# A change to a kernel

A Trainium2 kernel in raw Bass. Each change is traced through the code before it is run; then its result is given, and at the end why.

## The inputs

From the reference program:

~~~python
kernel_name = 'mk_xattn_ffn_d1_seqx_r8_75fbd6'
~~~

The reference program's inputs, by name, type and shape:

~~~text
x: float32 [2, 512, 128]
ctx_1024: float32 [2, 154, 128]
L0_xattn_ln_m_g: float32 [128]
L0_xattn_ln_m_b: float32 [128]
L0_xattn_ln_l_g: float32 [128]
L0_xattn_ln_l_b: float32 [128]
L0_xattn_Wq: float32 [128, 1024]
L0_xattn_Wkv: float32 [128, 2048]
L0_xattn_Wout: float32 [1024, 128]
L0_ffn_Wg: float32 [128, 8]
L0_ffn_W1: float32 [8, 128, 256]
L0_ffn_b1: float32 [8, 256]
L0_ffn_W2: float32 [8, 256, 128]
L0_ffn_b2: float32 [8, 128]
~~~

## The kernel

This version passes the check below. Parts that the changes do not touch are left out, as marked.

~~~python
from contextlib import ExitStack
import concourse.bass as bass
from concourse import mybir
F32 = mybir.dt.float32
F32R = mybir.dt.float32r
ALU = mybir.AluOpType
ACT = mybir.ActivationFunctionType
AX = mybir.AxisListType
P = 128
B, N, D = 2, 512, 128
M = 154
H, HD = 16, 64
PAIRS = H // 2
STEPS = PAIRS * B
J = N + M
QT = N // P
KT = 6
KP = J // KT
KW = 4 * KP
KR = J - KW
CT = 2
CP = M // CT
E, HID, TOPK = 8, 256, 2
HC = HID // P
EPS = 1e-5
SCALE = HD ** -0.5
UNITS = 6
TURN = 64
RING = 12
# ... lines 30 to 43 stand in the diff
def v_count(n, half):
    return n * 2 + half + 1
def xattn_moe(nc, x, ctx_in, g_m, b_m, g_l, b_l, wq, wkv, wout, wg, w1, b1, w2, b2, out):
    with ExitStack() as stack:
        def sb(name, shape, dt=F32):
            return stack.enter_context(nc.sbuf_tensor(name, shape, dt))
        def ps(name, shape):
            return stack.enter_context(nc.psum_tensor(name, shape, F32))
        def sem(name):
            return stack.enter_context(nc.semaphore(name))
        x_tok = sb("x_tok", [P, B, QT, D])
        acc = x_tok
        ctx_tok = sb("ctx_tok", [CP, B, CT, D])
# ... lines 57 to 62 stand in the diff
        ones_r = sb("ones_r", [P, KP], F32R)
        earlier = sb("earlier", [P, E, E])
        half_power = sb("half_power", [P, QT + CT])
        stats = sb("stats", [P, B, QT + CT, 6])
        moments = sb("moments", [P, B, QT + CT, 2])
        var_eps = sb("var_eps", [P, B, QT + CT])
        rstd = sb("rstd", [P, B, QT + CT])
        normed = sb("normed", [P, B, QT + CT, D])
        kv_t = sb("kv_t", [P, B, J])
# ... lines 72 to 79 stand in the diff
        q_pair = sb("q_pair", [P, QKB, 2, N], F32R)
# ... lines 81 to 87 stand in the diff
        recips = sb("recips", [P, 2, N])
        o_t = sb("o_t", [P, B, PAIRS, N])
        wout_sb = sb("wout_sb", [P, PAIRS, D])
# ... lines 91 to 111 left out
        sc = ps("sc", [P, 2, 2, N])
        mx = ps("mx", [P, 2, N])
        xo = ps("xo", [P, 2, N])
        pj = xo[:, 0, :]
        o_ps = xo[:, 1, :]
        x1_ps = [mx[:, 0, :], o_ps]
        logits_ps = [mx[:, 1, :], o_ps]
        hid_ps = sc[:, :, :, :].rearrange("p a b n -> p (a b) n")
        x_in = [sem(f"x_in{b}") for b in range(B)]
        ctx_loaded = sem("ctx_loaded")
        rows_loaded = sem("rows_loaded")
        wqk_loaded = [sem(f"wqk_loaded{i}") for i in range(2)]
        wv_loaded = sem("wv_loaded")
        w1_loaded = [sem(f"w1_loaded{i}") for i in range(2)]
# ... lines 126 to 131 stand in the diff
        setup_p = sem("setup_p")
        setup_v = sem("setup_v")
        var_ready = sem("var_ready")
        rstd_ready = sem("rstd_ready")
        normed_ready = sem("normed_ready")
        normed1_ready = sem("normed1_ready")
        norm_turned = sem("norm_turned")
        kv_ready = sem("kv_ready")
        ctx_gained = sem("ctx_gained")
# ... lines 141 to 146 stand in the diff
        wqk0_split = sem("wqk0_split")
        wv0_hi_ready = sem("wv0_hi_ready")
        wv0_split = sem("wv0_split")
        wv_hi_ready = sem("wv_hi_ready")
        wv_split = sem("wv_split")
        q_ready = sem("q_ready")
        k_ready = sem("k_ready")
        v_ready = sem("v_ready")
        q_hi_done = sem("q_hi_done")
        q_lo_done = sem("q_lo_done")
        k_hi_done = sem("k_hi_done")
        k_lo_done = sem("k_lo_done")
        v_copied = sem("v_copied")
        mx_ready = sem("mx_ready")
        max_done = sem("max_done")
        neg_ready = sem("neg_ready")
        neg_turned = sem("neg_turned")
        row_done = sem("row_done")
# ... lines 165 to 172 left out
        o_norm = sem("o_norm")
# ... lines 174 to 198 left out
        def y_ps(g, t):
            return sc[:, 0, 0, :] if g == B * E - 1 and t >= 2 else mx[:, g % 2, :]
        def k_cols(part):
            return slice(KW, J) if part else slice(0, KW)
        def k_width(part):
# ... lines 204 to 215 stand in the diff
                elif j > 1:
                    sp.wait_ge(wv_split, j - 1)
                sp.dma_start(wv_raw[:, :], wkv_two[:, PAIRS // 2 + j]).then_inc(wv_loaded, 16)
            def load_qk(pair):
                if pair == 2:
                    sp.wait_ge(wqk0_split, 1)
                elif pair > 2:
                    sp.wait_ge(wqk_split, pair - 2)
                sp.dma_start(wqk_raw[:, pair % 2, 0], wq_pair[:, pair]).then_inc(wqk_loaded[pair % 2], 16)
                sp.dma_start(wqk_raw[:, pair % 2, 1], wkv_pair[:, pair]).then_inc(wqk_loaded[pair % 2], 16)
            def load_w1(e):
                if e >= 2:
                    sp.wait_ge(w1_split, e - 1)
# ... lines 229 to 234 stand in the diff
            sp.dma_start(wg_sb[:, :], wg).then_inc(tail_loaded, 16)
            sp.dma_start(b2_sb[:, :], b2).then_inc(tail_loaded, 16)
# ... lines 237 to 248 stand in the diff
                sp.wait_ge(acc_v, QT * (B * E - 1) + t + 2)
                sp.dma_start(out[1].rearrange("(p t) d -> p t d", p=P)[:, t:t + 2], acc[:, 1, t:t + 2]) \
                  .then_inc(stored, 16)
            sp.wait_ge(stored, 16 * 3)
        @block.tensor
        def _(pe):
            def three(out_ap, st_hi, st_lo, mv_hi, mv_lo):
                pe.matmul(out_ap, st_hi, mv_hi, start=True, stop=False)
# ... lines 257 to 271 stand in the diff
                    at = slice(kt * KP, (kt + 1) * KP)
                    mm = three(to[0:KP, i * 2 * P:(i + 1) * 2 * P], kv_hi[:, b, at], kv_lo[:, b, at],
                               wv_hi[:, w, :], wv_lo[:, w, :])
                mm.then_inc(v_ready, 1)
            def lead(n, u, banks):
                pe.wait_ge(k_hi_done, 2 * n + (1 if u < QT else 2))
                tiles = [u] if u < QT else [2 * (u - QT), 2 * (u - QT) + 1]
                for i, t in enumerate(tiles):
                    for h in range(2):
                        r = slice(h * HD, (h + 1) * HD)
                        to = banks[:, h, 0:KW] if u < QT else banks[:, h, i * KR:(i + 1) * KR]
                        mm = pe.matmul(to, q_pair[r, n % QKB, 0, t * P:(t + 1) * P],
# ... lines 284 to 289 stand in the diff
                        pe.wait_ge(v_copied, v_count(*v_half(n - 2)))
                elif u == 1 and n >= 2:
                    pe.wait_ge(o_copied, n - 1)
                    if n >= 3:
                        pe.wait_ge(sum_copied, n - 2)
                elif u >= 2:
                    pe.wait_ge(max_done, n * UNITS + u - 1)
# ... lines 297 to 304 stand in the diff
                    pe.wait_ge(q_lo_done, later)
                    pe.wait_ge(k_lo_done, 2 * later)
                e = s * KT + kt
                if e >= 2:
                    pe.wait_ge(exp_done, e - 1)
                if kt == 1 and s >= 1:
                    pe.wait_ge(row_done, s + 1)
                at = slice(kt * KP, (kt + 1) * KP)
                for k_part, q_part in ((0, 0), (0, 1), (1, 0)):
                    for h in range(2):
                        r = slice(h * HD, (h + 1) * HD)
                        pe.matmul(sc[0:KP, kt % 2, h, :], k_pair[r, s % QKB, k_part, at],
                                  q_pair[r, s % QKB, q_part, :], start=(k_part + q_part == 0), stop=False)
                if kt == 0:
                    pe.wait_ge(row_done, s + 1)
                for h in range(2):
                    r = slice(h * HD, (h + 1) * HD)
                    mm = pe.matmul(sc[0:KP, kt % 2, h, :], ones_r[r, :], max_row[r, s % 2, :],
                                   start=False, stop=True)
                mm.then_inc(shifted, 1)
            def pv(s, kt):
                p = pair_of(s)
                if kt == 0:
                    pe.wait_ge(v_copied, v_count(s // 2, 1))
# ... lines 329 to 332 left out
                for h in range(2):
                    at = (p % 2) * P + h * HD
                    mm = pe.matmul(o_ps[h * HD:(h + 1) * HD, :], v_sb[0:KP, s // 2 % 2, kt, at:at + HD],
                                   probs[0:KP, e % RING, h, :], start=(kt == 0), stop=(kt == KT - 1))
                mm.then_inc(pv_done, 1)
            def total(s, bank=pj):
                pe.wait_ge(added, (KT - 1) * (s + 1))
                for h in range(2):
# ... lines 341 to 422 stand in the diff
                if r == PAIRS - 1:
# ... lines 424 to 441 stand in the diff
                    project_k(s + 2, 1, sc[:, 1, 0, :])
# ... lines 443 to 459 stand in the diff
                if b:
                    pe.wait_ge(acc_ready, 1)
                else:
                    pe.wait_ge(sum_copied, STEPS - 1)
                for t in range(QT):
                    mm = pe.transpose(pj[:, t * P:(t + 1) * P], normed[:, b, t, :], ident[:, :])
                mm.then_inc(x2_turned, 1)
            def logits(b):
# ... lines 468 to 470 left out
                for t in range(QT):
                    mm = pe.matmul(logits_ps[b][:, t * E:(t + 1) * E], kv_t[:, b, t * P:(t + 1) * P], wg_sb[:, :],
                                   start=True, stop=True)
                mm.then_inc(logits_ready, 1)
            def turn_scores(b):
# ... lines 476 to 478 left out
                for t in range(QT):
                    mm = pe.transpose(o_ps[0:E, t * P:(t + 1) * P], score[:, b, t, :], ident[:, :])
                mm.then_inc(score_turned, 1)
            def bias_term(b):
                pe.wait_ge(score_copied, b + 1)
                pe.wait_ge(x2_lo, b + 1)
                for t in range(QT):
                    mm = pe.matmul(pj[:, t * P:(t + 1) * P], score_t[:, b, t * P:(t + 1) * P],
                                   b2_sb[:, :], start=True, stop=True)
                mm.then_inc(bias_ready, 1)
            def hidden(g):
# ... lines 490 to 493 left out
                for c in range(HC):
# ... lines 495 to 499 left out
                    three(hid_ps[:, n % 4, :], w1_hi[:, e, c * P:(c + 1) * P], w1_lo[:, e, c * P:(c + 1) * P],
                          kv_hi[:, b, 0:N], kv_lo[:, b, 0:N]).then_inc(hid_ready, 1)
            def expert_out(g):
# ... lines 503 to 508 left out
                for t in range(QT):
                    for c in range(HC):
                        mm = pe.matmul(y_ps(g, t)[:, t * P:(t + 1) * P],
                                       relu_ring[:, (g * HC + c) % FR, t * P:(t + 1) * P],
                                       w2_sb[:, e * HC + c, :], start=(c == 0), stop=(c == HC - 1))
                    if g == B * E - 1 and t == 1:
# ... lines 515 to 524 stand in the diff
            for kt in range(3):
                pv(s, kt)
            turn_x2(0)
            for kt in range(3, KT):
                pv(s, kt)
            logits(0)
            for g in range(B * E):
                hidden(g)
                if g == 1:
                    pe.wait_ge(o_copied, STEPS)
# ... lines 535 to 552 left out
        def _(act):
# ... lines 554 to 558 left out
            def q_high(n, bank=sc[:, 0, 0, :]):
                act.wait_ge(q_ready, n + 1)
                act.activation(q_pair[:, n % QKB, 0, :], bank, ACT.Copy, scale=SCALE).then_inc(q_hi_done, 1)
            def k_high(n, half, bank):
                act.wait_ge(k_ready, 2 * n + half + 1)
                act.copy(k_pair[:, n % QKB, 0, k_cols(half)], bank[:, 0:k_width(half)]) \
                   .then_inc(k_hi_done, 1)
            def copy_v(n, half, banks=mx):
                act.wait_ge(v_ready, v_count(n, half))
                act.copy(v_sb[0:KP, n % 2, half * VH:(half + 1) * VH].rearrange("p k c -> p (k c)"),
                         banks.rearrange("p h n -> p (h n)")[0:KP, 0:VH * 2 * P]).then_inc(v_copied, 1)
            def exponent(s, kt):
# ... lines 571 to 576 left out
                act.activation(probs[0:KP, e % RING, :, :], sc[0:KP, kt % 2, :, :], ACT.Exp).then_inc(exp_done, 1)
            def copy_output(s):
                act.wait_ge(pv_done, KT * (s + 1))
                act.copy(o_t[:, batch_of(s), pair_of(s), :], o_ps[:, :]).then_inc(o_copied, 1)
            def copy_sum(s, bank=pj):
                act.wait_ge(sum_ready, s + 1)
                if s >= 2:
                    act.wait_ge(o_norm, s - 1)
                act.copy(recips[:, s % 2, :], bank[:, :]).then_inc(sum_copied, 1)
            act.wait_ge(wqk_loaded[0], 32)
            act.copy(wqk_hi[:, 0, :, :], wqk_raw[:, 0, :, :]).then_inc(wqk0_hi_ready, 1)
            act.wait_ge(cols_turned, 1)
            act.copy(cols[:, :], o_ps[:, 0:E * HC + 4]).then_inc(cols_ready, 1)
# ... lines 590 to 618 stand in the diff
                for kt in range(KT):
                    exponent(s, kt)
                if s + 2 < STEPS:
                    q_high(s + 2)
                    k_high(s + 2, 0, sc[:, 0, 1, :])
# ... lines 624 to 631 stand in the diff
            def copy_x2(b):
                act.wait_ge(x2_turned, b + 1)
                act.copy(kv_hi[:, b, 0:N], pj[:, :]).then_inc(x2_hi, 1)
                act.wait_ge(x2_lo, b + 1)
                act.copy(kv_t[:, b, 0:N], pj[:, :]).then_inc(x2_copied, 1)
            def relu(n):
# ... lines 638 to 640 left out
                act.activation(relu_ring[:, n % FR, :], hid_ps[:, n % 4, :], ACT.Relu,
                               bias=cols[:, n % (E * HC):n % (E * HC) + 1]).then_inc(relu_done, 1)
# ... lines 643 to 661 left out
        def _(dve):
            own = [0]
            def chained(op):
                op.then_inc(setup_v, 1)
                own[0] += 1
                dve.wait_ge(setup_v, own[0])
            def moments_of(b, tiles):
                for n, tile in tiles:
                    ins = dve.bn_stats(stats[0:tile.shape[0], b, n, :], tile)
                chained(ins)
                for n, tile in tiles:
                    ins = dve.bn_aggr(moments[0:tile.shape[0], b, n, :], stats[0:tile.shape[0], b, n, :])
                chained(ins)
# ... lines 675 to 679 left out
            def q_low(n, bank=sc[:, 0, 0, :]):
                dve.wait_ge(q_hi_done, n + 1)
                dve.scalar_tensor_tensor(q_pair[:, n % QKB, 1, :], bank, SCALE,
                                         q_pair[:, n % QKB, 0, :].bitcast(F32),
                                         ALU.mult, ALU.subtract).then_inc(q_lo_done, 1)
            def k_low(n, half, bank):
                dve.wait_ge(k_hi_done, 2 * n + half + 1)
                at = k_cols(half)
                dve.tensor_tensor(k_pair[:, n % QKB, 1, at], bank[:, 0:k_width(half)],
                                  k_pair[:, n % QKB, 0, at].bitcast(F32), ALU.subtract).then_inc(k_lo_done, 1)
# ... lines 690 to 706 left out
            def spread_max(n, bank=sc[:, 1, 1, :]):
                dve.wait_ge(neg_turned, n + 1)
                dve.tensor_tensor(max_row[:, n % 2, :].rearrange("p (t c) -> p t c", t=QT),
                                  bank[:, 0:P].unsqueeze(1).to_broadcast([P, QT, P]),
                                  sel[:, :].unsqueeze(2).to_broadcast([P, QT, P]), ALU.mult).then_inc(row_done, 1)
            def gather(s, kt):
                e = s * KT + kt
                dve.wait_ge(exp_done, e + 1)
                dve.wait_ge(added, (KT - 1) * s + kt - 1)
                dve.tensor_tensor(psum_acc[0:KP, s % 2, :, :], psum_acc[0:KP, s % 2, :, :],
                                  probs[0:KP, e % RING, :, :], ALU.add).then_inc(added, 1)
            def reciprocal(s, c):
                dve.wait_ge(sum_copied, s + 1)
# ... lines 720 to 726 stand in the diff
            def variance(b, first, last):
# ... lines 728 to 746 stand in the diff
            g = E * HC
            for i, at in enumerate(X_HALVES):
# ... lines 749 to 780 stand in the diff
            q_low(1, pj)
            k_low(1, 0, o_ps)
            for s in range(STEPS - 1):
                made = s + 2 < STEPS
                for u in range(UNITS):
                    reduce_max(s + 1, u)
                join_max(s + 1)
                if made:
                    q_low(s + 2)
                    k_low(s + 2, 0, sc[:, 0, 1, :])
                spread_max(s + 1)
                if made:
                    k_low(s + 2, 1, sc[:, 1, 0, :])
# ... lines 794 to 799 stand in the diff
                                  x_tok[:, b].rearrange("p t d -> p (t d)"), ALU.add).then_inc(x1_ready, 1)
                dve.wait_ge(x1_ready, b + 1)
                moments_of(b, [(t, acc[:, b, t, :]) for t in range(QT)])
                dve.tensor_scalar(var_eps[:, b, 0:QT], moments[:, b, 0:QT, 1], EPS, None, ALU.add) \
                   .then_inc(var_ready, 1)
            def norm_x1(b):
                dve.wait_ge(rstd_ready, RSTDS + b + 1)
                apply_norm(b, [(t, acc[:, b, t, :]) for t in range(QT)])
            def split_x2(b):
                dve.wait_ge(x2_hi, b + 1)
                dve.tensor_tensor(kv_lo[:, b, 0:N], pj[:, :], kv_hi[:, b, 0:N].bitcast(F32),
                                  ALU.subtract).then_inc(x2_lo, 1)
# ... lines 812 to 884 left out
        def _(pool):
            pool.memset(ident[:, :], 0.0).then_inc(setup_p, 1)
# ... lines 887 to 892 left out
            pool.affine_select(out=ident[:, :], in_=ident[:, :], compare_op=ALU.not_equal, fill=1.0,
                               base=0, pattern=[[-1, P]], channel_multiplier=1).then_inc(consts, 1)
            pool.affine_select(out=earlier[:, :, :], in_=earlier[:, :, :], compare_op=ALU.is_ge, fill=0.0,
                               base=-1, pattern=[[1, E], [-1, E]], channel_multiplier=0).then_inc(consts, 1)
            pool.affine_select(out=sel2[:, :, :], in_=sel2[:, :, :], compare_op=ALU.not_equal, fill=1.0,
# ... lines 898 to 939 stand in the diff
                                   ALU.subtract).then_inc(wv_split, 1)
            def split_w1(e):
                pool.wait_ge(w1_loaded[e % 2], 16 * (e // 2 + 1))
                pool.tensor_copy(w1_hi[:, e, :], w1_raw[:, e % 2, :]).then_inc(w1_hi_ready, 1)
                pool.wait_ge(w1_hi_ready, e + 1)
                pool.tensor_tensor(w1_lo[:, e, :], w1_raw[:, e % 2, :], w1_hi[:, e, :].bitcast(F32), ALU.subtract) \
                    .then_inc(w1_split, 1)
            def gather(s, kt):
# ... lines 948 to 953 left out
                else:
                    pool.wait_ge(added, (KT - 1) * s + kt - 1)
# ... lines 956 to 958 left out
            def normalise(s):
                pool.wait_ge(o_copied, s + 1)
                pool.wait_ge(recip_done, RC * (s + 1))
# ... lines 962 to 981 stand in the diff
            for b in range(B):
                if b:
                    pool.wait_ge(normed_ready, NORMED0 + QT)
                    gather(STEPS - 1, 4)
                    gather(STEPS - 1, 5)
                    normalise(STEPS - 2)
                    normalise(STEPS - 1)
                pool.wait_ge(var_ready, 2 * B + b + 1)
                pool.tensor_tensor(rstd[:, b, 0:QT], var_eps[:, b, 0:QT], half_power[:, 0:QT], ALU.pow) \
                    .then_inc(rstd_ready, 1)
# ... lines 992 to 1009 left out
~~~

## The check

Each version is built for the chip and then run in the instruction-level simulator with its race detector on. The run must end, and the outputs must be finite and agree with the reference within bounds. A version can fail by a data race, a semaphore race, a deadlock, NaN or inf, wrong values, a read of memory that it has not written, or a refusal by the build. The simulator fills memory that was never written with NaN and refuses most reads of bytes that still belong to an earlier tile. The race detector takes semaphore waits and drains, with what follows from them, as order. Queue order serves between TensorE's matmuls and transposes, except in the row-tile case below; on another engine it does not order a compute instruction's write after an earlier compute instruction's read, whatever the distance. It also counts as data races, when nothing orders them, two engines on one PSUM bank and 32-partition quadrant, reads included; two matmuls from different row tiles of one tiling mode into one bank and quadrant; and two Pool instructions in which different Q7 cores both read or both write the same 16 partitions, the cores being counted from each operand's start partition. A wait on an engine's compute instruction covers its earlier compute instructions. Most reads of SBUF or PSUM bytes last written under another tensor's name are refused, padding included.

## Change 1, to the kernel above

~~~diff
--- before.py
+++ after.py
@@ -30,14 +30,17 @@
 QKB = 2
 VH = KT // 2
 RC = 4
+WB = 4
 FR = 6
 NORMED0 = QT + CT
 RSTDS = B + 1
 X_HALVES = [slice(0, N // 2), slice(N // 2, N)]
 def pair_of(s):
-    return 2 * (s // 4) + s % 2
+    return 4 * (s // 8) + s % 4
 def batch_of(s):
-    return s // 2 % 2
+    return s // 4 % 2
+def v_weights(n):
+    return 2 * (n // 4) + n % 2
 def v_half(s):
     n = s // 2 + 1
     return (n, s % 2) if n < STEPS // 2 else None
@@ -57,6 +60,7 @@
         rows = sb("rows", [E * HC + 4, P])
         cols = sb("cols", [P, E * HC + 4])
         ident = sb("ident", [P, P])
+        ident_r = sb("ident_r", [P, P], F32R)
         sel = sb("sel", [P, QT])
         sel2 = sb("sel2", [P, 2, QT])
         ones = sb("ones", [P, HD])
@@ -72,8 +76,8 @@
         kv_hi = sb("kv_hi", [P, B, J], F32R)
         kv_lo = sb("kv_lo", [P, B, J], F32R)
         wqk_raw = sb("wqk_raw", [P, 2, 2, P])
-        wqk_hi = sb("wqk_hi", [P, 2, 2, P], F32R)
-        wqk_lo = sb("wqk_lo", [P, 2, 2, P], F32R)
+        wqk_hi = sb("wqk_hi", [P, WB, 2, P], F32R)
+        wqk_lo = sb("wqk_lo", [P, WB, 2, P], F32R)
         wv_raw = sb("wv_raw", [P, 2 * P])
         wv_hi = sb("wv_hi", [P, 2, 2 * P], F32R)
         wv_lo = sb("wv_lo", [P, 2, 2 * P], F32R)
@@ -81,7 +85,7 @@
         k_pair = sb("k_pair", [P, QKB, 2, J], F32R)
         v_sb = sb("v_sb", [P, 2, KT, 2 * P])
         part_max = sb("part_max", [P, 2, 2, QT])
-        neg_max = sb("neg_max", [P, 2, TURN])
+        neg_max = sb("neg_max", [P, 2, TURN], F32R)
         max_row = sb("max_row", [P, 2, N], F32R)
         probs = sb("probs", [P, RING, 2, N])
         psum_acc = sb("psum_acc", [P, 2, 2, N])
@@ -126,6 +130,7 @@
         tail_loaded = sem("tail_loaded")
         consts = sem("consts")
         sel_ready = sem("sel_ready")
+        ident_ready = sem("ident_ready")
         ones_ready = sem("ones_ready")
         cols_turned = sem("cols_turned")
         cols_ready = sem("cols_ready")
@@ -141,6 +146,7 @@
         kv_hi_ready = sem("kv_hi_ready")
         kv1_hi_ready = sem("kv1_hi_ready")
         kv_lo_ready = sem("kv_lo_ready")
+        kv_lo_pool = sem("kv_lo_pool")
         wqk_hi_ready = sem("wqk_hi_ready")
         wqk_split = sem("wqk_split")
         wqk0_hi_ready = sem("wqk0_hi_ready")
@@ -204,12 +210,12 @@
             return KR if part else KW
         @block.sync
         def _(sp):
-            for b in range(B):
+            def load_x(b):
                 sp.dma_start(x_tok[:, b], x[b].rearrange("(p t) d -> p t d", p=P)).then_inc(x_in[b], 16)
-                if b == 0:
-                    sp.dma_start(ctx_tok[:, :, :, :], ctx_in.rearrange("b (p t) d -> p b t d", p=CP)) \
-                      .then_inc(ctx_loaded, 16)
+            load_x(0)
             sp.dma_start(rows[0:E * HC, :], b1.rearrange("e (c p) -> (e c) p", p=P)).then_inc(rows_loaded, 16)
+            sp.dma_start(ctx_tok[:, :, :, :], ctx_in.rearrange("b (p t) d -> p b t d", p=CP)) \
+              .then_inc(ctx_loaded, 16)
             def load_v(j):
                 if j == 1:
                     sp.wait_ge(wv0_split, 1)
@@ -229,6 +235,9 @@
                 sp.dma_start(w1_raw[:, e % 2, :], w1[e]).then_inc(w1_loaded[e % 2], 16)
             load_qk(1)
             load_v(0)
+            load_x(1)
+            load_qk(2)
+            load_qk(3)
             load_v(1)
             sp.dma_start(wout_sb[:, :, :], wout.rearrange("(r p) d -> p r d", p=P)).then_inc(tail_loaded, 16)
             sp.dma_start(w2_sb[:, :, :], w2.rearrange("e (c p) d -> p (e c) d", p=P)).then_inc(tail_loaded, 16)
@@ -237,12 +246,12 @@
             for e in range(2):
                 load_w1(e)
             for s in range(STEPS):
-                if s % 4 < 2 and pair_of(s) + 2 < PAIRS:
-                    load_qk(pair_of(s) + 2)
-                if s % 4 == 2 and s // 4 + 2 < PAIRS // 2:
-                    load_v(s // 4 + 2)
-                if s >= 4 and s - 2 < E:
-                    load_w1(s - 2)
+                if s in (0, 1, 4, 5):
+                    load_qk(4 + s % 4 + (2 if s >= 4 else 0))
+                if s in (2, 6):
+                    load_v(2 + s // 4)
+                if s >= 8 and s - 6 < E:
+                    load_w1(s - 6)
             sp.wait_ge(acc_v, QT * E)
             sp.dma_start(out[0].rearrange("(p t) d -> p t d", p=P), acc[:, 0]).then_inc(stored, 16)
             for t in range(0, QT, 2):
@@ -257,15 +266,15 @@
                 pe.matmul(out_ap, st_hi, mv_lo, start=False, stop=False)
                 return pe.matmul(out_ap, st_lo, mv_hi, start=False, stop=True)
             def project_q(n, bank=sc[:, 0, 0, :]):
-                b, w = batch_of(n), pair_of(n) % 2
+                b, w = batch_of(n), pair_of(n) % WB
                 three(bank, wqk_hi[:, w, 0, :], wqk_lo[:, w, 0, :], kv_hi[:, b, 0:N], kv_lo[:, b, 0:N]) \
                     .then_inc(q_ready, 1)
             def project_k(n, half, bank):
-                b, w = batch_of(n), pair_of(n) % 2
+                b, w = batch_of(n), pair_of(n) % WB
                 three(bank[:, 0:k_width(half)], wqk_hi[:, w, 1, :], wqk_lo[:, w, 1, :], kv_hi[:, b, k_cols(half)],
                       kv_lo[:, b, k_cols(half)]).then_inc(k_ready, 1)
             def project_v(n, half, banks=mx):
-                b, w = n % B, n // B % 2
+                b, w = n // 2 % B, n % 2
                 to = banks.rearrange("p h n -> p (h n)")
                 for i in range(VH):
                     kt = half * VH + i
@@ -284,6 +293,9 @@
                                        k_pair[r, n % QKB, 0, k_cols(u >= QT)], start=True, stop=True)
                 mm.then_inc(mx_ready, 1)
             def lead_next(n, u):
+                if n == 1 and u < 2:
+                    pe.wait_ge(k_lo_done, 3 + u)
+                    pe.wait_ge(q_lo_done, 1 + u)
                 if u == 0:
                     pe.wait_ge(q_hi_done, n + 1)
                     if n >= 2 and v_half(n - 2):
@@ -297,8 +309,10 @@
                 lead(n, u, xo if u % 2 else mx)
             def turn_max(n, bank=sc[:, 1, 1, :]):
                 pe.wait_ge(neg_ready, n + 1)
-                pe.transpose(bank[:, 0:P], neg_max[:, :, :].rearrange("p h c -> p (h c)"), ident[:, :]) \
-                  .then_inc(neg_turned, 1)
+                if n == 0:
+                    pe.wait_ge(ident_ready, 1)
+                pe.matmul(bank[:, 0:P], neg_max[:, :, :].rearrange("p h c -> p (h c)"), ident_r[:, :],
+                          start=True, stop=True).then_inc(neg_turned, 1)
             def dots(s, kt):
                 if kt == 0:
                     later = min(s + 2, STEPS) if s >= 1 else 1
@@ -341,82 +355,71 @@
                     mm = pe.matmul(bank[h * HD:(h + 1) * HD, :], ones[0:KP, :], psum_acc[0:KP, s % 2, h, :],
                                    start=True, stop=True)
                 mm.then_inc(sum_ready, 1)
+            def keep_awake(times):
+                for _ in range(times):
+                    pe.matmul(sc[:, 1, 1, 0:P], ident[:, :], ident[:, :], start=True, stop=True)
+            def turn_inputs(b, n, to):
+                pe.wait_ge(normed1_ready if b else normed_ready, n + 1)
+                r = P if n < QT else CP
+                return pe.transpose(to, normed[0:r, b, n, :], ident[0:r, 0:r])
+            def project_first(bank, w, width):
+                pe.wait_ge(kv_hi_ready, 2)
+                pe.matmul(bank[:, 0:width], wqk_hi[:, 0, w, :], kv_hi[:, 0, 0:width], start=True, stop=False)
+                pe.wait_ge(wqk0_split, 1)
+                pe.matmul(bank[:, 0:width], wqk_lo[:, 0, w, :], kv_hi[:, 0, 0:width], start=False, stop=False)
+                pe.wait_ge(kv_lo_ready, 2)
+                return pe.matmul(bank[:, 0:width], wqk_hi[:, 0, w, :], kv_lo[:, 0, 0:width], start=False, stop=True)
             pe.wait_ge(consts, 1)
-            for _ in range(20):
-                pe.matmul(sc[:, 1, 1, 0:P], ident[:, :], ident[:, :], start=True, stop=True)
+            keep_awake(8)
             pe.wait_ge(rows_loaded, 16 * 5)
             pe.transpose(o_ps[:, 0:E * HC + 4], rows[:, :], ident[0:E * HC + 4, 0:E * HC + 4]) \
               .then_inc(cols_turned, 1)
-            def turn_first():
-                for n in range(QT + CT):
-                    pe.wait_ge(normed_ready, n + 1)
-                    if n < QT:
-                        mm = pe.transpose(mx[:, n // 2, n % 2 * P:(n % 2 + 1) * P], normed[:, 0, n, :], ident[:, :])
-                    else:
-                        at = slice((n - QT) * CP, (n - QT + 1) * CP)
-                        mm = pe.transpose(sc[:, 1, 0, at], normed[0:CP, 0, n, :], ident[0:CP, 0:CP])
-                    if n % 2:
-                        mm.then_inc(norm_turned, 1)
-            def turn_second(bank):
-                for n in range(QT + CT):
-                    pe.wait_ge(normed1_ready, n + 1)
-                    if n < QT:
-                        mm = pe.transpose(bank[:, 0, n * P:(n + 1) * P], normed[:, 1, n, :], ident[:, :])
-                    else:
-                        at = slice((n - QT) * CP, (n - QT + 1) * CP)
-                        mm = pe.transpose(bank[:, 1, at], normed[0:CP, 1, n, :], ident[0:CP, 0:CP])
-                    if n in (QT - 1, QT + CT - 1):
-                        mm.then_inc(norm_turned, 1)
-            def keep_awake(times):
-                for _ in range(times):
-                    pe.matmul(sc[:, 1, 1, 0:P], ident[:, :], ident[:, :], start=True, stop=True)
-            def project_first(bank, w, width):
-                pe.wait_ge(kv_hi_ready, 2)
-                pe.matmul(bank[:, 0:width], wqk_hi[:, 0, w, :], kv_hi[:, 0, 0:width], start=True, stop=False)
-                pe.matmul(bank[:, 0:width], wqk_lo[:, 0, w, :], kv_hi[:, 0, 0:width], start=False, stop=False)
-                pe.wait_ge(kv_lo_ready, 2)
-                return pe.matmul(bank[:, 0:width], wqk_hi[:, 0, w, :], kv_lo[:, 0, 0:width], start=False, stop=True)
-            turn_first()
-            keep_awake(6)
-            pe.wait_ge(wqk0_split, 1)
+            for n in range(QT):
+                mm = turn_inputs(0, n, mx[:, n // 2, n % 2 * P:(n % 2 + 1) * P])
+                if n % 2:
+                    mm.then_inc(norm_turned, 1)
+            keep_awake(3)
             project_first(pj, 0, N).then_inc(q_ready, 1)
-            project_first(sc[:, 0, 0, :], 1, KW).then_inc(k_ready, 1)
+            pe.wait_ge(cols_ready, 1)
+            project_first(o_ps, 1, KW).then_inc(k_ready, 1)
+            for n in range(QT, QT + CT):
+                mm = turn_inputs(0, n, sc[:, 0, 1, (n - QT) * CP:(n - QT + 1) * CP])
+            mm.then_inc(norm_turned, 1)
             pe.wait_ge(q_hi_done, 1)
             lead(0, 0, mx)
+            lead(0, 1, sc[:, 1])
+            pe.wait_ge(q_lo_done, 1)
+            pe.wait_ge(wqk_split, 1)
+            project_q(1, pj)
             pe.wait_ge(ctx_gained, 1)
-            lead(0, 1, sc[:, 1])
+            pe.wait_ge(wv0_split, 1)
+            project_v(0, 0, sc[:, 0])
             pe.wait_ge(max_done, 1)
             lead(0, 2, mx)
-            pe.wait_ge(q_lo_done, 1)
-            pe.wait_ge(cols_ready, 1)
-            pe.wait_ge(wv0_split, 1)
-            pe.wait_ge(kv_lo_ready, 3)
-            project_v(0, 0, xo)
-            project_k(0, 1, sc[:, 0, 1, :])
             pe.wait_ge(max_done, 2)
             lead(0, 3, sc[:, 1])
             pe.wait_ge(v_copied, 1)
-            project_v(0, 1, xo)
+            pe.wait_ge(kv_hi_ready, 3)
+            pe.wait_ge(kv_lo_pool, 1)
+            project_k(0, 1, sc[:, 0, 0, :])
             pe.wait_ge(max_done, 3)
             lead(0, 4, mx)
+            pe.wait_ge(k_lo_done, 1)
+            project_k(1, 0, o_ps)
             pe.wait_ge(max_done, 4)
             lead(0, 5, sc[:, 1])
-            pe.wait_ge(v_copied, 2)
-            pe.wait_ge(wqk_split, 1)
-            project_q(1, pj)
             pe.wait_ge(k_lo_done, 2)
-            turn_second(sc[:, 0])
-            project_k(1, 0, o_ps)
+            project_v(0, 1, sc[:, 0])
             pe.wait_ge(max_done, 5)
             project_k(1, 1, mx[:, 1, :])
             turn_max(0, mx[:, 0, :])
-            pe.wait_ge(kv_ready, 4)
+            pe.wait_ge(v_copied, 2)
             def out_project(b, bank, pairs):
-                pe.wait_ge(o_norm, STEPS - 6)
+                pe.wait_ge(o_norm, 4 * (b + 1))
                 for t in range(QT):
                     for r in pairs:
-                        if t == 0 and r >= PAIRS - 2:
-                            pe.wait_ge(o_norm, (STEPS if b else STEPS - 2) - (PAIRS - 1 - r))
+                        if t == 0 and r >= PAIRS // 2:
+                            pe.wait_ge(o_norm, 4 * (b + 2) + r + 1 - PAIRS // 2)
                         mm = pe.matmul(bank[:, t * P:(t + 1) * P], o_t[:, b, r, t * P:(t + 1) * P],
                                        wout_sb[:, r, :], start=(t == 0 and r == 0),
                                        stop=(t == QT - 1 and r == PAIRS - 1))
@@ -424,18 +427,20 @@
                     mm.then_inc(out_proj, 1)
             for s in range(STEPS - 1):
                 made = s + 2 < STEPS
-                for kt in range(KT):
+                ahead = 0 if s else 1
+                for kt in range(ahead):
                     dots(s, kt)
-                    if s == 0 and kt == 0:
-                        pe.wait_ge(q_lo_done, 2)
-                        pe.wait_ge(k_lo_done, 4)
-                    lead_next(s + 1, kt)
+                for kt in range(ahead, KT):
+                    dots(s, kt)
+                    lead_next(s + 1, kt - ahead)
+                if ahead:
+                    lead_next(s + 1, KT - 1)
                 if made:
                     pe.wait_ge(exp_done, s * KT + KT - 1)
-                    if s % 4 in (2, 3):
+                    if batch_of(s + 2) == 0:
                         pe.wait_ge(wqk_split, pair_of(s + 2))
-                    if s == 0:
-                        pe.wait_ge(kv_lo_ready, 5)
+                    elif s == 2:
+                        pe.wait_ge(kv_lo_pool, 3)
                     project_q(s + 2)
                     project_k(s + 2, 0, sc[:, 0, 1, :])
                     pe.wait_ge(exp_done, s * KT + KT)
@@ -443,17 +448,29 @@
                 else:
                     pe.wait_ge(tail_loaded, 16 * 4)
                     pe.wait_ge(max_done, (s + 2) * UNITS - 1)
-                    out_project(0, x1_ps[0], range(PAIRS - 2))
+                    out_project(0, x1_ps[0], range(PAIRS))
                 if v_half(s):
-                    if s % 4 == 2:
-                        pe.wait_ge(wv_split, s // 4 + 1)
+                    if v_weights(v_half(s)[0]) > 0:
+                        pe.wait_ge(wv_split, v_weights(v_half(s)[0]))
                     pe.wait_ge(max_done, (s + 2) * UNITS - 1)
                     project_v(*v_half(s))
                 pe.wait_ge(exp_done, s * KT + KT)
+                if s == 1:
+                    pe.wait_ge(max_done, (s + 2) * UNITS)
+                    for n in range(QT):
+                        mm = turn_inputs(1, n, pj[:, n * P:(n + 1) * P])
+                    mm.then_inc(norm_turned, 1)
+                    for n in range(QT, QT + CT):
+                        at = P + (n - QT) * CP
+                        mm = turn_inputs(1, n, sc[:, 1, 1, at:at + CP])
+                    mm.then_inc(norm_turned, 1)
                 turn_max(s + 1)
-                if s >= 1:
+                if s >= 2:
                     total(s - 1)
                 for kt in range(KT):
+                    if s == 1 and kt == 2:
+                        pe.wait_ge(kv_ready, 3)
+                        total(0)
                     pv(s, kt)
             def turn_x2(b):
                 pe.wait_ge(normed_ready, NORMED0 + QT * (b + 1))
@@ -515,10 +532,7 @@
                         mm.then_inc(y_ready, 1)
                 mm.then_inc(y_ready, 1)
             s = STEPS - 1
-            for kt in range(4):
-                dots(s, kt)
-            out_project(0, x1_ps[0], range(PAIRS - 2, PAIRS))
-            for kt in range(4, KT):
+            for kt in range(KT):
                 dots(s, kt)
             pe.wait_ge(sum_copied, s - 1)
             total(s - 1)
@@ -590,29 +604,35 @@
             for i, at in enumerate(X_HALVES):
                 act.wait_ge(kv_ready, i + 1)
                 act.copy(kv_hi[:, 0, at], kv_t[:, 0, at]).then_inc(kv_hi_ready, 1)
+            act.wait_ge(wv_loaded, 16)
+            act.copy(wv_hi[:, 0, :], wv_raw[:, :]).then_inc(wv0_hi_ready, 1)
+            q_high(0, pj)
+            k_high(0, 0, o_ps)
             g = E * HC
             act.wait_ge(cols_ready, 1)
             act.wait_ge(norm_turned, 3)
-            act.activation(kv_t[:, 0, N:J], sc[:, 1, 0, 0:M], ACT.Identity, bias=cols[:, g + 3:g + 4],
+            act.activation(kv_t[:, 0, N:J], sc[:, 0, 1, 0:M], ACT.Identity, bias=cols[:, g + 3:g + 4],
                            scale=cols[:, g + 2:g + 3]).then_inc(ctx_gained, 1)
             act.wait_ge(ctx_gained, 1)
             act.copy(kv_hi[:, 0, N:J], kv_t[:, 0, N:J]).then_inc(kv_hi_ready, 1)
-            q_high(0, pj)
-            k_high(0, 0, sc[:, 0, 0, :])
-            act.wait_ge(wv_loaded, 16)
-            act.copy(wv_hi[:, 0, :], wv_raw[:, :]).then_inc(wv0_hi_ready, 1)
-            copy_v(0, 0, xo)
-            k_high(0, 1, sc[:, 0, 1, :])
-            copy_v(0, 1, xo)
             q_high(1, pj)
-            act.wait_ge(norm_turned, 4)
-            act.activation(kv_t[:, 1, 0:N], sc[:, 0, 0, :], ACT.Identity, bias=cols[:, g + 1:g + 2],
-                           scale=cols[:, g:g + 1]).then_inc(kv_ready, 1)
-            act.wait_ge(norm_turned, 5)
-            act.activation(kv_t[:, 1, N:J], sc[:, 0, 1, 0:M], ACT.Identity, bias=cols[:, g + 3:g + 4],
-                           scale=cols[:, g + 2:g + 3]).then_inc(kv_ready, 1)
+            copy_v(0, 0, sc[:, 0])
+            k_high(0, 1, sc[:, 0, 0, :])
             k_high(1, 0, o_ps)
+            copy_v(0, 1, sc[:, 0])
             k_high(1, 1, mx[:, 1, :])
+            def second_inputs():
+                act.wait_ge(norm_turned, 4)
+                act.activation(kv_t[:, 1, 0:N], pj, ACT.Identity, bias=cols[:, g + 1:g + 2],
+                               scale=cols[:, g:g + 1]).then_inc(kv_ready, 1)
+                act.wait_ge(norm_turned, 5)
+                act.wait_ge(row_done, 3)
+                act.activation(kv_t[:, 1, N:J], sc[:, 1, 1, P:P + M], ACT.Identity, bias=cols[:, g + 3:g + 4],
+                               scale=cols[:, g + 2:g + 3]).then_inc(kv_ready, 1)
+            def second_high():
+                for i, at in enumerate([slice(0, N), slice(N, J)]):
+                    act.wait_ge(kv_ready, 3 + i)
+                    act.copy(kv_hi[:, 1, at], kv_t[:, 1, at]).then_inc(kv1_hi_ready, 1)
             for s in range(STEPS):
                 if s >= 1:
                     copy_output(s - 1)
@@ -624,8 +644,12 @@
                     k_high(s + 2, 1, sc[:, 1, 0, :])
                 if v_half(s):
                     copy_v(*v_half(s))
+                if s == 1:
+                    second_inputs()
                 if s >= 1:
                     copy_sum(s - 1)
+                if s == 1:
+                    second_high()
             def gate_exp_of(b):
                 act.wait_ge(gate_sub, b + 1)
                 act.activation(g_exp[:, b], g_sub[:, b], ACT.Exp).then_inc(gate_exp, 1)
@@ -720,7 +744,7 @@
                 at = recips[:, s % 2, c * P:(c + 1) * P]
                 dve.reciprocal(at, at).then_inc(recip_done, 1)
             chained(dve.memset(moments[:, :, :, :], 1.0))
-            dve.memset(neg_max[:, :, :], 0.0)
+            dve.memset(neg_max[:, :, :].bitcast(F32), 0.0)
             def input_tiles(b):
                 return [(t, x_tok[:, b, t, :]) for t in range(QT)] + \
                        [(QT + t, ctx_tok[:, b, t, :]) for t in range(CT)]
@@ -728,19 +752,12 @@
                 scale, eps = (1.0 + EPS, EPS * EPS) if first == 0 else (1.0, EPS)
                 dve.tensor_scalar(var_eps[:, b, first:last], moments[:, b, first:last, 1], scale, eps,
                                   ALU.mult, ALU.add).then_inc(var_ready, 1)
-            def inputs_split(at, i):
-                dve.wait_ge(kv_hi_ready, i + 1)
-                dve.tensor_tensor(kv_lo[:, 0, at], kv_t[:, 0, at], kv_hi[:, 0, at].bitcast(F32),
-                                  ALU.subtract).then_inc(kv_lo_ready, 1)
             dve.wait_ge(x_in[0], 16)
             moments_of(0, input_tiles(0)[0:QT])
             variance(0, 0, QT)
             dve.wait_ge(ctx_loaded, 16)
             moments_of(0, input_tiles(0)[QT:])
             variance(0, QT, QT + CT)
-            dve.wait_ge(wqk0_hi_ready, 1)
-            dve.tensor_tensor(wqk_lo[:, 0, :, :], wqk_raw[:, 0, :, :], wqk_hi[:, 0, :, :].bitcast(F32),
-                              ALU.subtract).then_inc(wqk0_split, 1)
             dve.wait_ge(rstd_ready, 1)
             apply_norm(0, input_tiles(0)[0:QT])
             dve.wait_ge(cols_ready, 1)
@@ -749,32 +766,27 @@
                 dve.wait_ge(norm_turned, i + 1)
                 dve.tensor_scalar(kv_t[:, 0, at], mx[:, i, 0:N // 2], cols[:, g:g + 1], cols[:, g + 1:g + 2],
                                   ALU.mult, ALU.add).then_inc(kv_ready, 1)
+            for i, at in enumerate(X_HALVES):
+                dve.wait_ge(kv_hi_ready, i + 1)
+                dve.tensor_tensor(kv_lo[:, 0, at], kv_t[:, 0, at], kv_hi[:, 0, at].bitcast(F32),
+                                  ALU.subtract).then_inc(kv_lo_ready, 1)
             dve.wait_ge(rstd_ready, 2)
             apply_norm(0, input_tiles(0)[QT:])
-            for i, at in enumerate(X_HALVES):
-                inputs_split(at, i)
-            dve.wait_ge(x_in[1], 16)
-            for n, tile in input_tiles(1)[0:QT]:
-                dve.bn_stats(stats[0:tile.shape[0], 1, n, :], tile)
-            inputs_split(slice(N, J), 2)
-            for n, tile in input_tiles(1)[QT:]:
-                ins = dve.bn_stats(stats[0:tile.shape[0], 1, n, :], tile)
-            chained(ins)
-            for n, tile in input_tiles(1):
-                ins = dve.bn_aggr(moments[0:tile.shape[0], 1, n, :], stats[0:tile.shape[0], 1, n, :])
-            chained(ins)
-            variance(1, 0, QT)
-            variance(1, QT, QT + CT)
+            q_low(0, pj)
+            k_low(0, 0, o_ps)
             reduce_max(0, 0)
-            q_low(0, pj)
-            k_low(0, 0, sc[:, 0, 0, :])
             reduce_max(0, 1, sc[:, 1])
             reduce_max(0, 2)
             reduce_max(0, 3, sc[:, 1])
-            k_low(0, 1, sc[:, 0, 1, :])
+            k_low(0, 1, sc[:, 0, 0, :])
             reduce_max(0, 4)
             reduce_max(0, 5, sc[:, 1])
             join_max(0)
+            def second_moments():
+                dve.wait_ge(x_in[1], 16)
+                moments_of(1, input_tiles(1))
+                variance(1, 0, QT)
+                variance(1, QT, QT + CT)
             dve.wait_ge(sel_ready, 1)
             spread_max(0, mx[:, 0, :])
             k_low(1, 1, mx[:, 1, :])
@@ -794,6 +806,8 @@
                 if s >= 1:
                     for c in range(RC):
                         reciprocal(s - 1, c)
+                else:
+                    second_moments()
             def x1_and_moments(b, bank):
                 dve.wait_ge(out_proj, b + 1)
                 dve.tensor_tensor(acc[:, b].rearrange("p t d -> p (t d)"), bank,
@@ -898,42 +912,47 @@
                                base=0, pattern=[[-TURN, 2], [-1, QT]], channel_multiplier=1).then_inc(consts, 1)
             pool.wait_ge(consts, 3)
             pool.tensor_tensor(sel[:, :], sel2[:, 0, :], sel2[:, 1, :], ALU.add).then_inc(sel_ready, 1)
+            pool.tensor_copy(ident_r[:, :], ident[:, :]).then_inc(ident_ready, 1)
             def split_qk(p):
                 pool.wait_ge(wqk_loaded[p % 2], 32 * (p // 2 + 1))
-                if p >= 2:
-                    pool.wait_ge(k_lo_done, 2 * (4 * (p // 2 - 1) + p % 2 + 2) + 2)
-                pool.tensor_copy(wqk_hi[:, p % 2, :, :], wqk_raw[:, p % 2, :, :]).then_inc(wqk_hi_ready, 1)
+                if p >= WB:
+                    pool.wait_ge(k_lo_done, 2 * (p + 1))
+                pool.tensor_copy(wqk_hi[:, p % WB, :, :], wqk_raw[:, p % 2, :, :]).then_inc(wqk_hi_ready, 1)
                 pool.wait_ge(wqk_hi_ready, p)
-                pool.tensor_tensor(wqk_lo[:, p % 2, :, :], wqk_raw[:, p % 2, :, :],
-                                   wqk_hi[:, p % 2, :, :].bitcast(F32), ALU.subtract).then_inc(wqk_split, 1)
+                pool.tensor_tensor(wqk_lo[:, p % WB, :, :], wqk_raw[:, p % 2, :, :],
+                                   wqk_hi[:, p % WB, :, :].bitcast(F32), ALU.subtract).then_inc(wqk_split, 1)
             def rstd_of(b, first, last, count):
                 pool.wait_ge(var_ready, count)
                 pool.tensor_tensor(rstd[:, b, first:last], var_eps[:, b, first:last], half_power[:, first:last],
                                    ALU.pow).then_inc(rstd_ready, 1)
             rstd_of(0, 0, QT, 1)
             rstd_of(0, QT, QT + CT, 2)
-            pool.wait_ge(kv_lo_ready, 2)
+            pool.wait_ge(wqk0_hi_ready, 1)
+            pool.tensor_tensor(wqk_lo[:, 0, :, :], wqk_raw[:, 0, :, :], wqk_hi[:, 0, :, :].bitcast(F32),
+                               ALU.subtract).then_inc(wqk0_split, 1)
             split_qk(1)
-            rstd_of(1, 0, QT + CT, 4)
             pool.wait_ge(wv0_hi_ready, 1)
             pool.tensor_tensor(wv_lo[:, 0, :], wv_raw[:, :], wv_hi[:, 0, :].bitcast(F32), ALU.subtract) \
                 .then_inc(wv0_split, 1)
-            pool.wait_ge(rstd_ready, RSTDS)
-            for n in range(QT + CT):
-                r, tile = (P, x_tok[:, 1, n, :]) if n < QT else (CP, ctx_tok[:, 1, n - QT, :])
-                pool.tensor_scalar(normed[0:r, 1, n, :], tile, moments[0:r, 1, n, 0:1], rstd[0:r, 1, n:n + 1],
-                                   ALU.subtract, ALU.mult).then_inc(normed1_ready, 1)
-            for i, at in enumerate([slice(0, N), slice(N, J)]):
-                pool.wait_ge(kv_ready, 2 + i + 1)
-                pool.tensor_copy(kv_hi[:, 1, at], kv_t[:, 1, at]).then_inc(kv1_hi_ready, 1)
-            for i, at in enumerate([slice(0, N), slice(N, J)]):
-                pool.wait_ge(kv1_hi_ready, i + 1)
-                pool.tensor_tensor(kv_lo[:, 1, at], kv_t[:, 1, at], kv_hi[:, 1, at].bitcast(F32),
-                                   ALU.subtract).then_inc(kv_lo_ready, 1)
+            pool.wait_ge(kv_hi_ready, 3)
+            pool.tensor_tensor(kv_lo[:, 0, N:J], kv_t[:, 0, N:J], kv_hi[:, 0, N:J].bitcast(F32),
+                               ALU.subtract).then_inc(kv_lo_pool, 1)
+            def second_norm():
+                rstd_of(1, 0, QT + CT, 4)
+                pool.wait_ge(rstd_ready, RSTDS)
+                for n in range(QT + CT):
+                    r, tile = (P, x_tok[:, 1, n, :]) if n < QT else (CP, ctx_tok[:, 1, n - QT, :])
+                    pool.tensor_scalar(normed[0:r, 1, n, :], tile, moments[0:r, 1, n, 0:1], rstd[0:r, 1, n:n + 1],
+                                       ALU.subtract, ALU.mult).then_inc(normed1_ready, 1)
+            def second_low():
+                for i, at in enumerate([slice(0, N), slice(N, J)]):
+                    pool.wait_ge(kv1_hi_ready, i + 1)
+                    pool.tensor_tensor(kv_lo[:, 1, at], kv_t[:, 1, at], kv_hi[:, 1, at].bitcast(F32),
+                                       ALU.subtract).then_inc(kv_lo_pool, 1)
             def split_v(j):
                 pool.wait_ge(wv_loaded, 16 * (j + 1))
                 if j >= 2:
-                    pool.wait_ge(v_copied, v_count(2 * j - 3, 1))
+                    pool.wait_ge(v_copied, v_count(j, 1))
                 pool.tensor_copy(wv_hi[:, j % 2, :], wv_raw[:, :]).then_inc(wv_hi_ready, 1)
                 pool.wait_ge(wv_hi_ready, j)
                 pool.tensor_tensor(wv_lo[:, j % 2, :], wv_raw[:, :], wv_hi[:, j % 2, :].bitcast(F32),
@@ -962,20 +981,28 @@
                 o = o_t[:, batch_of(s), pair_of(s), :]
                 pool.tensor_tensor(o, o, recips[:, s % 2, :], ALU.mult).then_inc(o_norm, 1)
             split_v(1)
+            split_qk(2)
+            split_qk(3)
             for s in range(STEPS - 1):
                 gather(s, 1)
                 gather(s, 2)
-                if s % 4 in (1, 2) and s // 4 + 1 < PAIRS // 2:
-                    split_qk(2 * (s // 4) + 2 + (s % 4 == 2))
-                if s % 4 == 3 and s // 4 + 2 < PAIRS // 2:
-                    split_v(s // 4 + 2)
+                if 4 <= s < 8:
+                    split_qk(s)
                 gather(s, 3)
                 if s >= 2:
                     normalise(s - 2)
                 gather(s, 4)
-                if s >= 4 and s - 4 < E:
-                    split_w1(s - 4)
+                if s in (5, 7):
+                    split_v(2 + s // 7)
+                if s in (2, 3):
+                    split_w1(s - 2)
+                if 8 <= s < 14:
+                    split_w1(s - 6)
                 gather(s, 5)
+                if s == 0:
+                    second_norm()
+                if s == 1:
+                    second_low()
             normalise(STEPS - 3)
             gather(STEPS - 1, 1)
             gather(STEPS - 1, 2)
~~~

### Trace

1. The diff, in its order.
 - `WB = 4`; `pair_of`, `batch_of` and `v_weights` put four steps of one batch together.
 - Adds `ident_r` (F32R, 512 B per partition); `wqk_hi` and `wqk_lo` go to 4 slots (+2048 B each); `neg_max` becomes F32R; new semaphores `ident_ready`, `kv_lo_pool`.
 - SP: `load_x(1)` moves later, and qk, v and w1 loads are rescheduled.
 - PE: slot and batch indices, `lead_next` waits for n = 1, and `turn_max` as a matmul.
 - PE prologue rewritten over mx, xo and sc; `out_project` counts changed; batch 1 inputs turned at s = 1 in `pj` and `sc[:, 1, 1]`; `total(0)` moved inside pv.
 - ACT: prologue order, `second_inputs`, `second_high`.
 - DVE: bitcast memset, `second_moments`, fewer splits. Pool: wqk0 split, context `kv_lo`, `second_norm`, `second_low`, split schedule.

2. Index maps. Steps 0..3 give pairs 0..3 of batch 0, 4..7 the same pairs of batch 1, 8..15 pairs 4..7. V block n serves steps 2n and 2n+1: n = 0, 2 use weights 0; n = 1, 3 use 1; n = 4, 6 use 2; n = 5, 7 use 3. Slot `n % 2` equals the weight index mod 2, and `n // 2 % B` is the batch. These agree.

3. Is a weight slot overwritten early? `split_qk(4)` waits `k_lo_done >= 2 * (p + 1)` = 10. Pair 0 is last used by step 4, whose second k_low makes 10. `split_qk(7)` waits 16, for step 7. `split_v(2)` waits `v_count(2, 1)` = 6 and `split_v(3)` waits 8, the last users of slots 0 and 1. For supply, `project_q(8)` waits `wqk_split` 4, and `split_qk(1..4)` make 4. V block 4 at s = 6 waits `wv_split` 2, made by Pool at s = 5. Closed by these counts.

4. Can SP block? `load_qk(2)` waits `wqk0_split`, which Pool makes before needing that load; `load_qk(3)` waits `wqk_split` 1, `load_v(1)` waits `wv0_split`. Later: qk 4, 5, v 2, qk 6, 7, v 3, w1 2..7. `split_qk(6)` wants `wqk_loaded[0]` 128, which is loads 0, 2, 4, 6 at 32 each. `load_w1(2)` waits `w1_split` 1, made at Pool s = 2. No cycle appears.

5. Prologue banks.
 - `pj`: `project_q(1, pj)` follows `q_lo_done` 1, so ACT's and DVE's reads are over.
 - `o_ps`: the cols copy is covered by `cols_ready`; `project_k(1, 0, o_ps)` follows `k_lo_done` 1.
 - `sc[:, 0, 1]`: the context turn is read by ACT, and `ctx_gained` 1 precedes `project_v(0, 0, sc[:, 0])`.
 - `sc[:, 0, 0]`: `project_k(0, 1)` follows `v_copied` 1; `project_v(0, 1)` follows `k_lo_done` 2.
 - mx: leads follow `max_done` 1, 3; `project_k(1, 1, mx[:, 1, :])` follows 5.
 The ACT order of k_high, (0,0), (0,1), (1,0), (1,1), matches PE's `k_ready` order. `dots(0, 0)` follows `v_copied` 2. Closed.

6. The first lead of step 1. DVE runs spread_max(0), k_low(1,1), q_low(1), k_low(1,0). `k_lo_done` 3 frees both mx banks, spread_max being earlier on DVE; `k_lo_done` 4 with `q_lo_done` 2 frees xo. `lead_next(1, 0)` writes mx and `lead_next(1, 1)` writes xo, so the waits `3 + u` and `1 + u` suffice.

7. The F32R turn. `ident_r` is written by Pool and `ident_ready` is awaited at n = 0. `neg_max` is zeroed through a bitcast, then filled by `join_max`, whose lines are left out. Rounding the maximum only changes the common shift, which cancels in the softmax. The Trainium skill does not say whether a builder objects to the bitcast memset; the printed lines show no refusal.

8. Second batch inputs: is there a deadlock? DVE runs `second_moments` at s = 0, Pool `second_norm` after `gather(0, 5)`, giving `var_ready` 4 and `rstd_ready` 3 as awaited. PE at s = 1 waits `normed1_ready` 1..6. ACT `second_inputs` waits `norm_turned` 4 and 5, then `row_done` 3, which needs `turn_max(2)`; PE issues that without needing ACT's output. PE then needs `kv_ready` 3 only, before `total(0)`. `copy_sum(0)` and `second_high` follow, and `second_low` supplies `kv_lo_pool` 3 for s = 2. No cycle.

9. `pj` at s = 1. `pe.wait_ge(max_done, (s + 2) * UNITS)` is 18, so reduce_max(2,5) has read it before the turn. `total(0)` overwrites it after `kv_ready` 3, ACT's first read. Closed.

10. `sc[:, 1, 1]` at s = 1. The context turn writes columns 128..281 after `exp_done` 12. `turn_max(2)` writes columns 0..127 of the same bank. ACT reads with
 `act.wait_ge(row_done, 3)` then `act.activation(kv_t[:, 1, N:J], sc[:, 1, 1, P:P + M], ...)`, incrementing `kv_ready` to 4. That wait keeps ACT's read after `turn_max(2)` and after DVE's spread_max(2).
 What keeps PE's next write to this bank after ACT's read? The next one is `dots(2, 1)`, which writes `sc[0:KP, 1, h, :]`, so h = 1 covers columns 0..511 of partitions 0..110.

11. PE waits before that write.
 - `kv_ready` 3, satisfied by the `pj` activation, one instruction before the read in question.
 - In `dots(2, 0)`: `q_lo_done` 4, `k_lo_done` 8, `exp_done` 11 and `row_done` 3. `k_low(3, 1)` depends on ACT's `k_high(3, 1)`, which ACT issues before `second_inputs`.
 - In `lead_next(3, 0)`: `q_hi_done` 4, `v_copied` `v_count(1, 1)` = 4, and `k_hi_done` 7; all stand before `second_inputs` on ACT.
 - In `dots(2, 1)`: e = 13, so `exp_done` 12, again earlier on ACT; and `row_done` 3, the event ACT itself waits for.
 The waits that would cover the read come later: `lead_next(3, 1)` waits `o_copied` 2 and `sum_copied` 1, and `dots(2, 2)` waits `exp_done` 13. Both follow `dots(2, 1)`. `total(0)` waits only on `added` for step 0. Four lines inside `pv` are left out; they existed when no batch 1 turn stood in this bank, and step 1's probabilities need no ACT instruction past `exp_done` 12. The printed waits leave the pair unordered.

12. Consequence. ACT's read and PE's write are both released by `row_done` 3 and share bytes, bank and quadrants. The Trainium skill's PSUM page says hardware does not arbitrate two engines on one bank and quadrant, and that such a collision raises an error. In time ACT probably reads during pv(1), but the detector counts order, not time.

13. Remaining places. `out_project(0)` waits `o_norm` 4, then 9..12 for pairs 4..7 (steps 8..11); batch 1 waits 8, then 13..16. These match. SBUF growth is 4.5 KiB; the total cannot be formed, several allocations being left out.

14. Weighing. The prologue, slot reuse and counts close. The one open place is `dots(2, 1)` overwriting `sc[:, 1, 1]` with no wait on `kv_ready` 4, missing on every schedule. The forecast is a data race; a build objection to the F32R handling ranks far behind.

Verdict before the run: it fails with a data race (chance of passing: 12 in 100).

### Result

The version failed with a data race.

~~~text
PsumBankConflict: PSUM bank conflict (core 0): PE WRITE(sc) and the earlier Activation READ(sc) both use PSUM bank 3, partitions 0-31, and nothing orders them: the earlier instruction is Activation instruction #44 and engine PE is only synchronized with Activation instructions through #43.
Prior Instruction I-2851 : ACT Activation wait:S[row_done]>=3 out=[dt.float32@kv_t_set+1178:[[1332, 128], [1, 154]]] in=[dt.float32@sc_set+1664:[[2048, 128], [1, 154]], dt.float32@cols_set+19:[[20, 128], [1, 1]], dt.float32@cols_set+18:[[20, 128], [1, 1]], 0] func=ActivationFunctionType.Identity  update:S[kv_ready]++1
Current Instruction I-521 :  PE Matmult out=[dt.float32@sc_set+1536:[[2048, 111], [1, 512]]] in=[dt.float32r@q_pair_set+131072:[[2048, 64], [1, 512]], dt.float32r@k_pair_set+170607:[[2664, 64], [1, 111]]] start_tensor_calc=True stop_tensor_calc=False tile_size=(64, 128) tile_position=(64, 0) 
~~~

## Trying a fix

Step 11 found it: I-2851 is ACT's context read, `sc[:, 1, 1, P:P + M]`, instruction #44; I-521 is the h = 1 matmul of `dots(2, 1)`. `kv_ready` 3 covers ACT through #43 only. Bank 3 needs count 4, taken at the existing wait before `total(0)`.

~~~diff
--- before.py
+++ after.py
@@ -470,5 +470,5 @@
                 for kt in range(KT):
                     if s == 1 and kt == 2:
-                        pe.wait_ge(kv_ready, 3)
+                        pe.wait_ge(kv_ready, 4)
                         total(0)
                     pv(s, kt)
~~~

Count 4 is raised by the reading activation itself, so `total(0)` and every later PE write follow both batch 1 reads. ACT's read needs `row_done` 3, whose `turn_max(3 - 1)` and `spread_max` precede any need of `total(0)`; no cycle appears. No space is added. The remaining risk is a second fault that the first one hid, in the rewritten prologue or in left-out lines; the printed counts close there, so passing is favoured. Chance of passing: 77 in 100.

The patched version passed the check.

The pass confirms that `kv_ready` 4 orders the context read before `dots(2, 1)`; the patched version was not run on a chip. The patch cures the race but orders more than it needs. `total(0)`, the rest of `pv(1, kt)` from kt = 2 and `dots(2, 0)` now follow that read too, though none of them writes bank 3. Keeping count 3 before `total(0)` and adding a wait for count 4 inside `dots` at s = 2, kt = 1 would keep that overlap.

## Why change 1 failed

The deciding rule is that two engines on one PSUM bank and quadrant need order. It comes from the check and the Trainium skill's PSUM page. The earlier kernel turned batch 1 in the prologue and held the PE with `pe.wait_ge(kv_ready, 4)` before the loop; the change removed that line.

On a chip. Whether the two meet depends on timing (not run); ACT probably reads first.

The trace in hindsight. The cause was reached correctly before the run. Steps 10 and 11 decided it, and both hold: they name the shared bank and show that the PE waits they list before `dots(2, 1)` stop short of the read. The two printed waits they do not list, `neg_ready` 3 in `turn_max(2)` and `v_copied` 2 in `pv(1, 0)`, do not cover it either.

Recounted: `exp_done` 12, `max_done` 18, `v_count(1, 1)` = 4, `o_norm` 9 to 12 and 13 to 16, 4.5 KiB growth.

Step 11 leaned on left-out lines of `pv`; the message settles that they add no order that covers the read. Step 7 left open whether the build accepts the F32R `neg_max` and the bitcast memset. The patched version keeps both and passed, so it does in this check. Step 12's timing, "during pv(1)", stays a guess.

To carry over. When a change moves a staging read into a PSUM bank that a steady loop reuses, find the next access by another engine to that bank and quadrant, reads included, and check that the read is covered before it: by a wait, directly or through a third engine, on the read's own increment or that of a later compute instruction on the reading engine, not the one before, or by a drain of the reading engine with what follows from it. When a prologue block is moved, check where its closing wait, here `kv_ready` 4, went.
